# A change to a kernel

A Trainium2 kernel in raw Bass. Each change is traced through the code before it is run; then its result is given, and at the end why.

## The inputs

From the reference program:

~~~python
kernel_name = 'mk_gnn_ffn_d4_gnn_r32_3b1894'
~~~

The reference program's inputs, by name, type and shape:

~~~text
x: float32 [256, 768]
src: int32 [8192]
dst: int32 [8192]
edge_type_34: int32 [8192]
L0_gnn_W1: float32 [768, 6144]
L0_gnn_a_src1: float32 [8, 768]
L0_gnn_a_dst1: float32 [8, 768]
L0_gnn_b1: float32 [6144]
L0_gnn_W2: float32 [6144, 768]
L0_gnn_a_src2: float32 [1, 768]
L0_gnn_a_dst2: float32 [1, 768]
L0_gnn_b2: float32 [768]
L0_ffn_fc1_w: float32 [96, 768]
L0_ffn_fc1_b: float32 [96]
L0_ffn_fc2_w: float32 [768, 96]
L0_ffn_fc2_b: float32 [768]
L0_ffn_gate_pair: float32 [6, 2, 768]
L0_ffn_atom_in_w: float32 [5, 96, 768]
L0_ffn_atom_in_b: float32 [5, 96]
L0_ffn_atom_out_w: float32 [5, 768, 96]
L0_ffn_atom_out_b: float32 [5, 768]
L0_ffn_balance_bias: float32 [6, 2]
L1_gnn_W1: float32 [768, 6144]
L1_gnn_a_src1: float32 [8, 768]
L1_gnn_a_dst1: float32 [8, 768]
L1_gnn_b1: float32 [6144]
L1_gnn_W2: float32 [6144, 768]
L1_gnn_a_src2: float32 [1, 768]
L1_gnn_a_dst2: float32 [1, 768]
L1_gnn_b2: float32 [768]
L1_ffn_W1: float32 [512, 768]
L1_ffn_b1: float32 [512]
L1_ffn_W2: float32 [768, 512]
L1_ffn_b2: float32 [768]
L1_ffn_Wo: float32 [768, 768]
L1_ffn_bo: float32 [768]
L1_ffn_gamma: float32 [768]
L1_ffn_beta: float32 [768]
L2_gnn_W: float32 [768, 768]
L2_gnn_b: float32 [768]
L2_ffn_router_w: float32 [768, 8]
L2_ffn_router_b: float32 [8]
L2_ffn_w1: float32 [8, 768, 64]
L2_ffn_w2: float32 [8, 768, 64]
L2_ffn_w3: float32 [8, 64, 768]
L3_gnn_W_rel: float32 [34, 768, 768]
L3_gnn_W_root: float32 [768, 768]
L3_gnn_b_rgcn: float32 [768]
L3_gnn_W_gcn: float32 [768, 768]
L3_gnn_b_gcn: float32 [768]
L3_ffn_Wr: float32 [768, 8]
L3_ffn_br: float32 [8]
L3_ffn_W1: float32 [8, 768, 96]
L3_ffn_b1: float32 [8, 96]
L3_ffn_W2: float32 [8, 96, 768]
L3_ffn_b2: float32 [8, 768]
L3_ffn_ln_g: float32 [768]
L3_ffn_ln_b: float32 [768]
~~~

## The kernel

This version passes the check below. Parts that the changes do not touch are left out, as marked.

~~~python
from contextlib import ExitStack, contextmanager
import numpy as np
import concourse.bass as bass
from concourse import mybir
FP32 = mybir.dt.float32
BF16 = mybir.dt.bfloat16
FP32R = mybir.dt.float32r
INT32 = mybir.dt.int32
UINT32 = mybir.dt.uint32
ALU = mybir.AluOpType
ACT = mybir.ActivationFunctionType
AX = mybir.AxisListType
P = 128
N = 256
M = N // P
D = 768
K = D // P
E = 8192
ET = E // P
G = 4
RING = 3
HEADS = 8
REL = 34
HALF = D // 2
NONE = -1.0e30
LN_EPS = 1e-5
DUMP = REL * N
ROWS = DUMP + 2 * N
NCLS, ATOMS, FH = 6, 5, 96
INNER = 512
# ... lines 31 to 33 left out
    def __init__(self, eng, sem):
        self.eng, self.sem, self.base, self.n = eng, sem, 0, 0
    def __call__(self, ins):
        ins.then_inc(self.sem, 1)
        self.n += 1
        self.eng.wait_ge(self.sem, self.base + self.n)
    @contextmanager
    def loop(self, first, last, each):
        before = self.n
        with self.eng.Fori(first, last) as i:
            self.base, self.n = (i - first) * each + before, 0
            yield i
            assert self.n == each, self.n
        self.base, self.n = 0, before + (last - first) * each
def gnn_ffn_kernel(nc, t):
    ctx = ExitStack()
    with ctx:
        def sb(name, shape, dt=FP32):
            return ctx.enter_context(nc.sbuf_tensor(name, shape, dt))
        def sem(name):
            return ctx.enter_context(nc.semaphore(name))
# ... lines 55 to 59 left out
        xT_lo = sb("xT_lo", [P, K, N], FP32R)
        h_hi = sb("h_hi", [P, M, D], FP32R)
        h_lo = sb("h_lo", [P, M, D], FP32R)
        hid_hi = sb("hid_hi", [P, K, N], FP32R)
        hid_lo = sb("hid_lo", [P, K, N], FP32R)
        z_b = sb("z_b", [P, K, N])
        h_sb = z_b[:, :, :].rearrange("p (m a) n -> p m (a n)", m=M)
        neg_b = sb("neg_b", [P, K, N])
        xn = neg_b[:, :, :].rearrange("p (m a) n -> p m (a n)", m=M)
# ... lines 69 to 115 left out
        rstd = sb("rstd", [P, M])
        gp = h_sb[0:NCLS, :, :]
        bb = sb("bb", [NCLS, 2])
        gate = sb("gate", [NCLS, 40])
# ... lines 120 to 130 left out
        def batches(buf):
            return buf[:, 0:RING * G * N // 2].bitcast(BF16).rearrange("p (a g n) -> p a g n", a=RING, g=G)
        all_src, all_dst = batches(spare), batches(a_bc[:, :, :].rearrange("p a n -> p (a n)"))
        hrow = prob[0:FH + 1, 0, :]
        bank = [ctx.enter_context(nc.psum_tensor(f"bank{i}", [P, 512], FP32)) for i in range(8)]
        table = nc.dram_tensor("table", (ROWS, N), FP32, kind="Internal").ap()
# ... lines 137 to 142 left out
        ld_mid, ld_gate = sem("ld_mid"), sem("ld_gate")
# ... lines 144 to 153 left out
        ln_var, ln_std, ln_xn, ln_t, ln_high, ln_low = [sem("ln_" + s) for s in ("var", "std", "xn", "t", "high", "low")]
        h_mm, h_kept, h_high, h_low = sem("h_mm"), sem("h_kept"), sem("h_high"), sem("h_low")
        scored, src_row, masked, exped, normed = [sem(s) for s in ("scored", "src_row", "masked", "exped", "normed")]
        aT_mm, aT_high, aT_low = sem("aT_mm"), sem("aT_high"), sem("aT_low")
# ... lines 158 to 169 left out
        def nth(c):
            return c - 1 if c < C_GAT[1] else c - 3
        NTH_GAT = (0, 18)
        SHAPES = {C_FFN0: (P, (3, 3), (ATOMS + 1) * FH), C_FFN0 + 1: (FH + 1, (3, 3), D), C_FFN1: (P, (3, 3), INNER),
                  C_FFN1 + 1: (P, (3, 1), D), C_FFN2: (P, (3, 3), INNER), C_FFN2 + 1: (P, (3, 3), INNER),
                  C_FFN2 + 2: (P, (3, 1), D), C_FFN3 + 1: (HID3 + 1, (3, 3), D), C_FFN3 + 2: (HID3 + 1, (1, 1), D)}
        WHOLE = (P, (3, 3), D)
        def used(c):
            return c + 3
        NCONST = 7
        LD_MID = {1: 16 * 3, 2: 16 * 6, 3: 16 * 11}
        def row_tiles(dram, n):
            return dram.rearrange("(k p) n -> p k n", p=n)
        def flat(ap):
            return ap.rearrange("p a b -> p (a b)")
        NODE_BANKS = [[(3, 0, 512, 0), (5, 0, 256, 512)], [(6, 0, 512, 0), (7, 0, 256, 512)]]
        SUM_BANKS = [[(0, 0, 512, 0), (2, 0, 256, 512)], [(1, 0, 512, 0), (2, 256, 512, 512)]]
        HT3 = [[flat(ap[0:HID3 + 1, 2 * j:2 * j + 2, :]) for ap in (hid_hi, hid_lo)] for j in range(3)] + \
              [[ap[0:HID3 + 1, 0, 0:512] for ap in (h_hi, h_lo)]]
        ZT = [flat(ap[0:FH + 1, 2:6, :])[:, 0:ATOMS * P] for ap in (hid_hi, hid_lo)]
        REL_A = [alpha, prob]
        REL_T = [(hid_hi, hid_lo), (xT_hi, xT_lo)]
# ... lines 192 to 197 left out
            def load(n, dram, shape=WHOLE):
                rows_, tiles, cols = shape
                for p in range(2):
                    sp.wait_ge(w_high[p], n)
                    sp.wait_ge(w_low[p], n)
                    sp.dma_start(w_in[0:rows_, p, 0:tiles[p], 0:cols],
                                 row_tiles(dram, rows_)[:, p * tiles[0]:p * tiles[0] + tiles[p], :]).then_inc(w_full[p], 16)
            def load_chunk(c, dram):
                load(nth(c), dram, SHAPES.get(c, WHOLE))
            def gat(layer):
                w1, w2, n0 = t[f"L{layer}_gnn_W1"], t[f"L{layer}_gnn_W2"], NTH_GAT[layer]
                load(n0 + 1, w1[:, 0:D])
                if layer == 0:
                    sp.wait_ge(zeroed, 1)
                    sp.dma_start(table.rearrange("(p t) n -> p t n", p=P),
                                 zrow[:, :].unsqueeze(1).to_broadcast([P, ROWS // P, N])).then_inc(cleared, 16)
                with sp.Fori(0, HEADS - 1) as h:
                    load(h * 2 + (n0 + 2), w1[:, bass.ds((h + 1) * D, D)])
                    load(h * 2 + (n0 + 3), w2[bass.ds(h * D, D), :])
                load(n0 + 2 * HEADS, w2[(HEADS - 1) * D:HEADS * D, :])
# ... lines 218 to 240 left out
        def _(pool):
# ... lines 242 to 256 left out
            pool.iota(iota[:, :], pattern=[[1, N]], base=0, channel_multiplier=0,
                      allow_small_or_imprecise_dtypes=True).then_inc(consts, 1)
            pool.iota(pcol[:, :], pattern=[[0, 1]], base=DUMP, channel_multiplier=1,
                      allow_small_or_imprecise_dtypes=True).then_inc(consts, 1)
            pool.iota(iota8[:, :], pattern=[[1, 8]], base=-8, channel_multiplier=0,
                      allow_small_or_imprecise_dtypes=True).then_inc(consts, 1)
            def low(n, half, shape=WHOLE):
                rows_, tiles, cols = shape
                pool.wait_ge(w_high[1], n + 1)
                pool.tensor_tensor(w_lo[0:rows_, half, 3:3 + tiles[1], 0:cols], w_in[0:rows_, 1, 0:tiles[1], 0:cols],
                                   w_hi[0:rows_, half, 3:3 + tiles[1], 0:cols].bitcast(FP32), ALU.subtract).then_inc(w_low[1], 1)
            def low_chunk(c):
                low(nth(c), c % 2, SHAPES.get(c, WHOLE))
            def index(b):
                pool.wait_ge(e_added, b * (16 * G) + 16)
                pool.wait_ge(b_first, b + 1)
                step(pool.tensor_tensor(row_f[:, :], spill[:, bass.ds(b * G, G)], first[:, :], ALU.mult))
                step(pool.tensor_tensor(row_f[:, :], row_f[:, :], key[:, bass.ds(b * G, G)], ALU.add))
                pool.sem_inc(b_turn, 1)
                step(pool.tensor_copy(row_i[:, :], row_f[:, :]))
                pool.sem_inc(b_taken, 1)
            def add(b, g):
                pool.wait_ge(b_kept, b * 2 + (g // 2 + 1))
                pool.wait_ge(e_added, b * (16 * G) + (16 * g + 16))
                pool.sem_inc(b_turn, 1)
                pool.indirect_dma_start(
                    out=table, out_offset=bass.IndirectOffsetOnAxis(ap=row_i[:, g:g + 1], axis=0),
                    in_=rows[:, g, :], in_offset=None, compute_op=ALU.add).then_inc(e_added, 16)
            def batch(b):
                index(b)
                for g in range(G):
                    add(b, g)
            def gat(layer):
                c0, n0, b0 = C_GAT[layer], NTH_GAT[layer], layer * HEADS
                def head(h):
                    low(h * 2 + (n0 + 2), 0)
                    batch(h + (b0 - 1))
                    low(h * 2 + (n0 + 3), 1)
                for half in range(2):
                    low(n0 + 2 + half, half)
                with step.loop(1, HEADS - 1, 3) as h:
                    head(h)
                low(n0 + 2 * HEADS, 1)
                low_chunk(c0 + 18)
                batch(HEADS - 2 + b0)
                low_chunk(c0 + 19)
                batch(HEADS - 1 + b0)
# ... lines 304 to 307 left out
            pool.indirect_dma_start(
                out=table, out_offset=bass.IndirectOffsetOnAxis(ap=dump_i[:, :], axis=0),
                in_=zrow[:, :], in_offset=None, compute_op=ALU.add).then_inc(e_added, 16)
            gat(0)
            low(NTH_GAT[1] + 1, 0)
# ... lines 313 to 321 left out
        def _(pe):
            def mm(out, lhsT, rhs, start=True, stop=True, **kw):
                return pe.matmul(out, lhsT, rhs, start=start, stop=stop, **kw)
            def mm3(outs, lhsT, start, stop, **kw):
                for a in range(2):
                    for out, rhs in outs:
                        for b in range(2 - a):
                            last = mm(out, lhsT[a], rhs[b], start and a + b == 0, stop and a == 1, **kw)
                return last
            def part(hi, lo, *idx):
                return hi[idx], lo[idx]
            def weights(n):
                for p in range(2):
                    pe.wait_ge(w_low[p], n + 1)
            def chunk(c):
                weights(nth(c))
            def seed(banks):
                for b in banks:
                    last = mm(bank[b][:, :], zero[:, 0:P], zero[:, :], True, False, skip_group_check=True)
                return last
            def transposed(i):
                for m in range(M):
                    pe.wait_ge(ln_xn, 2 * i + m + 1)
                    for j in range(3):
                        for k in (2 * j, 2 * j + 1):
                            last = pe.transpose(bank[3 + j][:, (k % 2) * N + m * P:(k % 2) * N + (m + 1) * P],
                                                xn[:, m, k * P:(k + 1) * P], ident[:, :])
                        if m == M - 1:
                            last.then_inc(ln_t, 1)
                pe.wait_ge(ln_low, 3 * i + 3)
            def nodes(m, banks, lhs, rhs):
                n = len(lhs)
                for k in range(n):
                    last = mm3([(bank[b][:, c0:c1], rhs(k, o, o + c1 - c0)) for (b, c0, c1, o) in banks[m]],
                               lhs[k], k == 0, k == n - 1)
                return last
            def add(m, lhs, rhs, end=False):
                n = len(lhs)
                for k in range(n):
                    last = mm3([(bank[b][:, c0:c1], rhs(k, o, o + c1 - c0)) for (b, c0, c1, o) in SUM_BANKS[m]],
                               lhs[k], False, end and k == n - 1, skip_group_check=True)
                return last
            def node_tile(hi, lo, m, ks):
                return [(hi[:, k, m * P:(m + 1) * P], lo[:, k, m * P:(m + 1) * P]) for k in range(ks)]
            def of_w(half, rows_=P):
                return lambda k, c0, c1: (w_hi[0:rows_, half, k, c0:c1], w_lo[0:rows_, half, k, c0:c1])
            def of_h(sm, c0, c1):
                return h_hi[:, sm, c0:c1], h_lo[:, sm, c0:c1]
            def batch_keys(b):
                pe.wait_ge(b_hot, b + 1)
                for g in range(G):
                    last = mm(bank[7][:, g * P:(g + 1) * P], ones[:, :], kdiag[:, g, :])
                last.then_inc(b_key, 1)
            def batch_rows(b, j, to=7):
                pe.wait_ge(b_same, b + 1)
                if j == 1 and to == 7:
                    pe.wait_ge(b_kept, b * 2 + 1)
                for g in range(2):
                    last = mm(bank[to][:, g * N:(g + 1) * N], same[:, 2 * j + g, :], osrc[:, 2 * j + g, :])
                last.then_inc(b_rows, 1)
            def spread(u):
                pe.wait_ge(scored, u + 1)
                for m in range(M):
                    last = mm(bank[7][:, m * P:(m + 1) * P], scal[:, m:m + 1].to_broadcast([P, P]), ident[:, :])
                last.then_inc(src_row, 1)
            def turn(u):
                pe.wait_ge(normed, u + 1)
                for sm in range(M):
                    for m in range(M):
                        last = pe.transpose(bank[7][:, sm * N + m * P:sm * N + (m + 1) * P], alpha[:, m, sm * P:(sm + 1) * P], ident[:, :])
                last.then_inc(aT_mm, 1)
            def parts_kept(u):
                pe.wait_ge(aT_low, u + 1)
                pe.wait_ge(h_low, u + 1)
            def gat(layer, between=lambda: None):
                c0, n0, b0 = C_GAT[layer], NTH_GAT[layer], layer * HEADS
                def up(h, n, first=False):
                    for m, banks in ((0, (5, 6)), (1, (3, 4))):
                        if not first:
                            pe.wait_ge(z_kept, (h + HEADS * layer) * 3 + (-2 if m == 0 else 0))
                        if m == 1:
                            between() if first else batch_rows(h + (b0 - 1), 0)
                        for k in range(K):
                            if m == 0 and k % 3 == 0:
                                pe.wait_ge(w_low[k // 3], n + 1)
                            last = mm3([(bank[banks[j]][:, 0:HALF], part(w_hi, w_lo, slice(0, P), 0, k, slice(j * HALF, (j + 1) * HALF)))
                                        for j in range(2)],
                                       part(xT_hi, xT_lo, slice(0, P), k, slice(m * P, (m + 1) * P)), k == 0, k == K - 1)
                        last.then_inc(*((h_mm, 1) if m == 0 else (w_used, 2 if first else 1)))
                    if not first:
                        batch_rows(h + (b0 - 1), 1)
                def down(h, n, i0, i1, last_head=False):
                    for i in range(i0, i1):
                        m, k = i // K, i % K
                        if m == 0 and k % 2 == 0:
                            pe.wait_ge(hid_low, (h + HEADS * layer) * 3 + (k // 2 + 1))
                        if m == 0 and k % 3 == 0:
                            pe.wait_ge(w_low[k // 3], n + 1)
                        last = mm3([(bank[b][:, c0_:c1], of_w(1)(k, o, o + c1 - c0_)) for (b, c0_, c1, o) in SUM_BANKS[m]],
                                   part(hid_hi, hid_lo, slice(0, P), k, slice(m * P, (m + 1) * P)), False,
                                   last_head and k == K - 1, skip_group_check=True)
                    if i1 == M * K:
                        last.then_inc(w_used, 2 if last_head else 1)
                def attend(h):
                    for j, b in enumerate((5, 3, 4)):
                        for k in (2 * j, 2 * j + 1):
                            for sm in range(M):
                                last = mm3([(bank[b][:, (k % 2) * N:(k % 2 + 1) * N], part(aT_hi, aT_lo, slice(0, P), sm))],
                                           of_h(sm, k * P, (k + 1) * P), sm == 0, sm == M - 1)
                        last.then_inc(att_mm, 1)
                up(0, n0 + 1, True)
                pe.wait_ge(*((e_mask, 1) if layer == 0 else (b_kept, 2 * b0)))
                seed((0, 1, 2))
                spread(9 * layer)
                turn(9 * layer)
                parts_kept(9 * layer)
                attend(0)
                with pe.Fori(1, HEADS) as h:
                    batch_keys(h + (b0 - 1))
                    up(h, h * 2 + n0)
                    down(h - 1, h * 2 + (n0 + 1), 0, 3)
                    pe.wait_ge(b_kept, h * 2 + 2 * b0)
                    spread(h + 9 * layer)
# ... lines 445 to 449 left out
                batch_keys(HEADS - 1 + b0)
                down(HEADS - 1, n0 + 2 * HEADS, 0, M * K, True)
                pe.wait_ge(b_same, HEADS + b0)
                spread(HEADS + 9 * layer)
                pe.wait_ge(h_high, (HEADS + 9 * layer) * 4 + 4)
                for j in range(2):
                    batch_rows(HEADS - 1 + b0, j, to=j)
# ... lines 457 to 464 left out
            def count():
                def count_batch(b, a):
                    pe.wait_ge(e_hot, b + 1)
                    for g in range(G):
                        for m in range(M):
                            last = mm(bank[0][:, m * N:(m + 1) * N], all_dst[:, a, g, m * P:(m + 1) * P], all_src[:, a, g, :],
                                      False, False, skip_group_check=True)
                    last.then_inc(e_used, 1)
                with pe.Fori(0, ET // G // RING) as i:
                    for a in range(RING):
                        count_batch(i * RING + a, a)
                for a in range(ET // G % RING):
                    count_batch(ET // G // RING * RING + a, a)
                mm(bank[0][:, :], zero[:, 0:P], zero[:, :], False, True, skip_group_check=True).then_inc(e_cnt, 1)
            gat(0, count)
            transposed(1)
# ... lines 481 to 500 left out
            def columns(count, half, hi, lo, ks, first_bank, marks):
                for c in range(count):
                    for k in range(ks):
                        last = mm3([(bank[first_bank + c // 2][:, (c % 2) * N:(c % 2 + 1) * N], part(hi, lo, slice(0, P), k))],
                                   of_w(half)(k, c * P, (c + 1) * P), k == 0, k == ks - 1)
                    if c % 2:
                        last.then_inc(marks[c // 2], 1)
# ... lines 508 to 521 left out
            def gcn(s, half, c):
                chunk(c)
                nodes(0, NODE_BANKS, node_tile(xT_hi, xT_lo, 0, K), of_w(half)).then_inc(g_mm, 1)
                nodes(1, NODE_BANKS, node_tile(xT_hi, xT_lo, 1, K), of_w(half)).then_inc(w_used, 1)
                pe.wait_ge(e_cntT_low, 1)
                pe.wait_ge(g_low, 2 * s + 2)
                for m in range(M):
                    nodes(m, NODE_BANKS, [part(cntT_hi, cntT_lo, slice(0, P), sm, slice(m * P, (m + 1) * P)) for sm in range(M)],
                          of_h).then_inc(g_out, 1)
            def router(s):
                pe.wait_ge(rw_low, s - 1)
                for m in range(M):
                    for k in range(K):
                        last = mm3([(bank[6][:, m * 8:(m + 1) * 8], part(rw_hi, rw_lo, slice(0, P), slice(k * 8, (k + 1) * 8)))],
                                   part(xT_hi, xT_lo, slice(0, P), k, slice(m * P, (m + 1) * P)), k == 0, k == K - 1)
                last.then_inc(f_mm[s], 1)
# ... lines 538 to 564 left out
            def turn_rel(r, half):
                pe.wait_ge(r_norm, r + 1)
                for sm in range(M):
                    for m in range(M):
                        last = pe.transpose(bank[7][:, sm * N + m * P:sm * N + (m + 1) * P], REL_A[half][:, m, sm * P:(sm + 1) * P], ident[:, :])
                last.then_inc(r_t, 1)
            def mean(r):
                pe.wait_ge(r_tlow, r + 1)
                for j in range(3):
                    for k in (2 * j, 2 * j + 1):
                        for sm in range(M):
                            last = mm3([(bank[3 + j][:, (k % 2) * N:(k % 2 + 1) * N], part(aT_hi, aT_lo, slice(0, P), sm))],
                                       of_h(sm, k * P, (k + 1) * P), sm == 0, sm == M - 1)
                    last.then_inc(r_mm, 1)
            def relation(r, half, ahead=True, end=False):
                if ahead:
                    turn_rel(r + 1, 1 - half)
                pe.wait_ge(r_low, r * 3 + 3)
                weights(r + nth(C_REL))
                add(0, node_tile(*REL_T[half], 0, K), of_w(half), end)
                if ahead:
                    mean(r + 1)
                add(1, node_tile(*REL_T[half], 1, K), of_w(half), end).then_inc(w_used, 1)
# ... lines 588 to 593 left out
            relation(REL - 2, 0)
            relation(REL - 1, 1, False, True)
            transposed(7)
            gcn(1, 0, C_GCN3)
# ... lines 598 to 613 left out
            for m in range(M):
                last = nodes(m, NODE_BANKS, [[ap[:, (e % 2) * N + m * P:(e % 2) * N + (m + 1) * P] for ap in HT3[e // 2]] for e in range(EXP3)],
                             lambda e, a, b: of_w(e // K, HID3 + 1)(e if e < K else (e - K) * 3, a, b))
                last.then_inc(w_used, 1)
        @block.scalar
        def _(act):
# ... lines 620 to 626 left out
            def row_bc(out, dram, mark):
                act.dma_start(out, dram.partition_broadcast(P)).then_inc(mark, 16)
            def load_heads(layer, h):
                for j, a in enumerate(("a_src1", "a_dst1")):
                    row_bc(a_bc[:, j, :], t[f"L{layer}_gnn_{a}"][bass.ds(h, 1), :].rearrange("a n -> (a n)"), ld_a)
            def load_last(layer):
                for j, a in enumerate(("a_src2", "a_dst2")):
                    row_bc(a_bc[:, j, :], t[f"L{layer}_gnn_{a}"][0, :], ld_a)
            def keep(out, ps, mark, func=ACT.Copy, **kw):
                act.activation(out, ps, func, **kw).then_inc(mark, 1)
            def high(n, free, half, shape=WHOLE):
                rows_, tiles, cols = shape
                act.wait_ge(w_used, free)
                for p in range(2):
                    act.wait_ge(w_full[p], n * 16)
                    keep(w_hi[0:rows_, half, 3 * p:3 * p + tiles[p], 0:cols], w_in[0:rows_, p, 0:tiles[p], 0:cols], w_high[p])
            def high_chunk(c):
                high(nth(c), used(c - 2), c % 2, SHAPES.get(c, WHOLE))
            deviations = [0]
            def deviation(*tiles):
                for m in tiles:
                    deviations[0] += 1
                    act.wait_ge(ln_var, deviations[0])
                    keep(std[:, m:m + 1], mv[:, m, 1:2], ln_std, ACT.Sqrt, bias=LN_EPS)
            def transposed(i):
                for j in range(3):
                    act.wait_ge(ln_t, 3 * i + j + 1)
                    keep(flat(xT_hi[:, 2 * j:2 * j + 2, :]), bank[3 + j][:, :], ln_high)
            def attend(u, ahead):
                act.wait_ge(masked, u + 1)
                for m in range(M):
                    keep(prob[:, m, :], score[:, m, :], exped, ACT.Exp, bias=small[:, m:m + 1])
                ahead()
                act.wait_ge(aT_mm, u + 1)
                keep(flat(aT_hi[:, :, :]), bank[7][:, :], aT_high)
            def batch_rows(b, j, at=7):
                if j == 0:
                    act.wait_ge(e_added, b * (16 * G) + 16)
                act.wait_ge(b_rows, b * 2 + (j + 1))
                keep(flat(rows[:, 2 * j:2 * j + 2, :]), bank[at][:, :], b_kept)
            def gat(layer, after):
                c0, n0, b0 = C_GAT[layer], NTH_GAT[layer], layer * HEADS
                def head(h, ahead, first_head=False, last_head=False):
                    u = h + 9 * layer
                    for m, banks in ((0, (5, 6)), (1, (3, 4))):
                        if m == 0:
                            act.wait_ge(h_mm, h + (HEADS * layer + 1))
                        else:
                            act.wait_ge(w_used, h * 2 + used(c0))
                        for out, mark in ((h_sb, h_kept), (h_hi, h_high)):
                            for j in range(2):
                                keep(out[:, m, j * HALF:(j + 1) * HALF], bank[banks[j]][:, 0:HALF], mark)
                        if not first_head:
                            batch_rows(h + (b0 - 1), m)
                    if not last_head:
                        high(h * 2 + (n0 + 2), h * 2 + (c0 + 3), 0)
                    attend(u, ahead)
                    n2 = n0 + 2 * HEADS if last_head else h * 2 + (n0 + 3)
                    if last_head:
                        high(n2, h * 2 + (c0 + 4), 1)
                    a = (h + HEADS * layer) * 3
                    for j, b in enumerate((5, 3, 4)):
                        act.wait_ge(att_mm, a + (j + 1))
                        for k in (2 * j, 2 * j + 1):
                            last = act.activation(z_b[:, k, :], bank[b][:, (k % 2) * N:(k % 2 + 1) * N], ACT.Identity,
                                                  bias=b1_head[:, k:k + 1])
                        last.then_inc(z_kept, 1)
                    for j in range(3):
                        act.wait_ge(z_neg, a + (j + 1))
                        keep(neg_b[:, 2 * j:2 * j + 2, :], neg_b[:, 2 * j:2 * j + 2, :], z_exp, ACT.Exp)
                    if not last_head:
                        high(n2, h * 2 + (c0 + 4), 1)
                    for j in range(3):
                        act.wait_ge(elu, a + (j + 1))
                        keep(hid_hi[:, 2 * j:2 * j + 2, :], neg_b[:, 2 * j:2 * j + 2, :], hid_high)
                head(0, lambda: load_heads(layer, 1), first_head=True)
                with act.Fori(1, HEADS - 1) as h:
                    head(h, lambda: load_heads(layer, h + 1))
                head(HEADS - 1, lambda: load_last(layer), last_head=True)
                high(nth(c0 + 18), c0 + 17, 0, SHAPES.get(c0 + 18, WHOLE))
                act.wait_ge(w_used, used(c0 + 17))
                for out, mark in ((h_sb, h_kept), (h_hi, h_high)):
                    for m in range(M):
                        for (b, c0_, c1, o) in SUM_BANKS[m]:
                            keep(out[:, m, o:o + c1 - c0_], bank[b][:, c0_:c1], mark)
                attend(HEADS + 9 * layer, after)
                high_chunk(c0 + 19)
            deviation(0, 1)
            transposed(0)
            high(1, 1, 0)
            act.wait_ge(ld_const, 16 * 6)
            act.wait_ge(e_cnt, 1)
            load_heads(0, 0)
            gat(0, lambda: load_heads(1, 0))
            act.dma_start(gp[:, :, :], t["L0_ffn_gate_pair"]).then_inc(ld_gate, 16)
            deviation(0, 1)
            transposed(1)
            for j in range(2):
                batch_rows(HEADS * 1 - 1, j, at=j)
            row_bc(bias_bc[:, :], t["L1_gnn_b2"], ld_bias)
            act.wait_ge(f_dve[0], 1)
            keep(gate[:, 8:11], gate[:, 0:3], f_act[0], ACT.Sqrt)
            act.wait_ge(f_dve[0], 2)
            keep(gate[:, 24:26], gate[:, 22:24], f_act[0], ACT.Exp)
            act.wait_ge(f_mm[0], 1)
            keep(hrow[0:FH, :], bank[3][0:FH, 0:N], f_act[0], ACT.Gelu, bias=sbias[0:FH, 0:1])
            act.wait_ge(w_used, used(C_FFN0))
            for a in range(ATOMS):
                keep(hat[0:FH, a * NCLS:(a + 1) * NCLS], bank[4][0:FH, a * NCLS:(a + 1) * NCLS], f_act[0], ACT.Gelu,
                     bias=sbias[0:FH, a + 1:a + 2])
            act.wait_ge(f_dve[0], 4)
            keep(hid_hi[0:FH + 1, 0, :], hrow, f_act[0])
            act.wait_ge(f_dve[0], 6)
            keep(ZT[0], zt, f_act[0])
            high(NTH_GAT[1] + 1, used(C_GAT[1] - 2), 0)
            deviation(0, 1)
            transposed(2)
            gat(1, lambda: None)
            deviation(0, 1)
            transposed(3)
            for j in range(2):
                batch_rows(HEADS * 2 - 1, j, at=j)
            row_bc(hbias_bc[:, :], t["L1_ffn_bo"], ld_mid)
            row_bc(gamma_bc[:, :], t["L1_ffn_gamma"], ld_mid)
            row_bc(beta_bc[:, :], t["L1_ffn_beta"], ld_mid)
            row_bc(bias_bc[:, :], t["L2_gnn_b"], ld_bias)
            for c in range(INNER // P):
                act.wait_ge(*((f_mm[1], 1) if c < 2 else (w_used, used(C_FFN1))))
                for out in (z_b, hid_hi):
                    keep(out[:, c, :], bank[3 + c // 2][:, (c % 2) * N:(c % 2 + 1) * N], f_act[1], ACT.Relu,
                         bias=sbias[:, 6 + c:7 + c])
            high_chunk(C_FFN1 + 2)
            act.wait_ge(e_cntT, 1)
            keep(flat(cntT_hi[:, :, :]), bank[1][:, :], e_cntT_high)
            act.wait_ge(e_deg, 1)
            keep(sd[:, :], deg[:, :], e_std, ACT.Sqrt)
            for c in range(K):
                act.wait_ge(*((f_mm[1], 2 + c // 2) if c < 4 else (w_used, used(C_FFN1 + 1))))
                for out in (neg_b, xT_hi):
                    keep(out[:, c, :], bank[5 + c // 2][:, (c % 2) * N:(c % 2 + 1) * N], f_act[1], ACT.Identity,
                         bias=sbias[:, 10 + c:11 + c])
            high_chunk(C_GCN2)
            deviation(0, 0, 1, 1)
            high_chunk(C_FFN2)
            def gcn(s, c):
                act.wait_ge(e_dinv, 1)
                for m in range(M):
                    act.wait_ge(*((g_mm, s + 1) if m == 0 else (w_used, used(c))))
                    for out, mark in ((h_sb, g_kept), (h_hi, g_high)):
                        for (b, c0, c1, o) in NODE_BANKS[m]:
                            keep(out[:, m, o:o + c1 - c0], bank[b][:, c0:c1], mark, scale=dinv[:, m:m + 1])
# ... lines 778 to 798 left out
            for m in range(M):
                act.wait_ge(*((f_mm[2], 4) if m == 0 else (w_used, used(C_FFN2 + 2))))
                for (b, c0, c1, o) in NODE_BANKS[m]:
                    keep(outb[:, m, o:o + c1 - c0], bank[b][:, c0:c1], f_act[2])
            deviation(0, 1)
            transposed(6)
            keep(h_hi[:, :, :], xn[:, :, :], x_high)
            act.wait_ge(e_added, 16 * ET + 16)
            def load_counts(r, half):
                act.dma_start(ct[:, half, :, :], table[bass.ds(r * N, N), :].rearrange("(m p) n -> p m n", p=P))\
                   .then_inc(ld_ct[half], 16)
# ... lines 810 to 836 left out
            act.wait_ge(f_dve[3], 2)
            keep(h_sb[:, :, :], h_sb[:, :, :], f_act[3], ACT.Gelu_apprx_tanh)
            high_chunk(C_FFN3 + 2)
            for j in range(4):
                act.wait_ge(f_mm[3], 3 + j)
                keep(HT3[j][0], bank[3 + j][0:HID3 + 1, :], f_act[3])
            deviation(0, 1)
        @block.vector
        def _(dve):
            step = Steps(dve, dve_step)
            add_, mul, mx = ALU.add, ALU.mult, ALU.max
            def tt(out, a, b, op):
                return dve.tensor_tensor(out, a, b, op)
            def ts(out, a, s1, op0, s2=None, op1=None):
                return dve.tensor_scalar(out, a, s1, s2, op0, op1) if op1 is not None else dve.tensor_scalar(out, a, s1, None, op0)
            def dot(out, a, b, acc, op0=mul, op1=add_):
                return dve.tensor_tensor_reduce(out=out, in0=a, in1=b, scale=1.0, scalar=0.0, op0=op0, op1=op1, accum_out=acc)
            def low_of(out, whole, high_, mark):
                tt(out, whole, high_.bitcast(FP32), ALU.subtract).then_inc(mark, 1)
            def low(n, half, shape=WHOLE):
                rows_, tiles, cols = shape
                dve.wait_ge(w_high[0], n + 1)
                low_of(w_lo[0:rows_, half, 0:tiles[0], 0:cols], w_in[0:rows_, 0, 0:tiles[0], 0:cols],
                       w_hi[0:rows_, half, 0:tiles[0], 0:cols], w_low[0])
            def low_chunk(c):
                low(nth(c), c % 2, SHAPES.get(c, WHOLE))
            moments_taken = [0]
            def moments(buf, m):
                for j in range(2):
                    last = dve.bn_stats(stats[:, m, j, :], buf[:, m, j * HALF:(j + 1) * HALF])
                step(last)
                dve.bn_aggr(mv[:, m, :], flat(stats[:, m, :, :])).then_inc(ln_var, 1)
                moments_taken[0] += 1
                dve.wait_ge(ln_std, moments_taken[0])
                step(dve.reciprocal(rstd[:, m:m + 1], std[:, m:m + 1]))
            def normalise(m):
                moments(x_sb, m)
                ts(xn[:, m, :], x_sb[:, m, :], mv[:, m, 0:1], ALU.subtract, rstd[:, m:m + 1], mul).then_inc(ln_xn, 1)
            def transposed(i):
                for j in range(3):
                    dve.wait_ge(ln_high, 3 * i + j + 1)
                    low_of(flat(xT_lo[:, 2 * j:2 * j + 2, :]), bank[3 + j][:, :], flat(xT_hi[:, 2 * j:2 * j + 2, :]), ln_low)
            def turned(i, bias=None):
                dve.wait_ge(ln_xn, 2 * i + 2)
                transposed(i)
                if bias is not None:
                    dve.wait_ge(ld_bias, 16 * (bias + 1))
                    for m in range(M):
                        last = tt(x_sb[:, m, :], x_sb[:, m, :], bias_bc[:, :], add_)
                    step(last)
            def scores(u, layer, ahead):
                dve.wait_ge(ld_a, u * 32 + 32)
                for j, m in ((0, 0), (1, 0), (0, 1), (1, 1)):
                    dve.wait_ge(h_kept, u * 4 + (2 * m + 2))
                    last = dot(junk[:, :], h_sb[:, m, :], a_bc[:, j, :], scal[:, 2 * j + m:2 * j + m + 1])
                    if (j, m) == (0, 1):
                        last.then_inc(scored, 1)
                        dve.wait_ge(scored, u + 1)
                    else:
                        step(last)
                dve.wait_ge(h_high, u * 4 + 4)
                low_of(h_lo[:, :, :], h_sb[:, :, :], h_hi[:, :, :], h_low)
                dve.wait_ge(src_row, u + 1)
                for m in range(M):
                    last = ts(score[:, m, :], bank[7][:, 0:N], scal[:, 2 + m:3 + m], add_)
                step(last)
                step(dve.scalar_tensor_tensor(flat(leaky[:, :, :]), flat(score[:, :, :]), 0.2, flat(score[:, :, :]), mul, mx))
                step(tt(flat(score[:, :, :]), flat(leaky[:, :, :]), flat(mask[:, :, :]), add_))
                dve.tensor_reduce(small[:, 0:M], score[:, :, :], AX.X, mx, negate=True).then_inc(masked, 1)
                ahead()
                for m in range(M):
                    dve.wait_ge(exped, u * 2 + m + 1)
                    last = dot(leaky[:, m, :], prob[:, m, :], cnt[:, layer, m, :], small[:, 2 + m:3 + m])
                step(last)
                if layer == 1:
                    step(ts(small[:, 2:4], small[:, 2:4], 1e-16, add_))
                step(dve.reciprocal(small[:, 4:6], small[:, 2:4]))
                for m in range(M):
                    last = ts(alpha[:, m, :], leaky[:, m, :], small[:, 4 + m:5 + m], mul)
                last.then_inc(normed, 1)
                dve.wait_ge(aT_high, u + 1)
                low_of(flat(aT_lo[:, :, :]), bank[7][:, :], flat(aT_hi[:, :, :]), aT_low)
            def batch_firsts(b):
                dve.wait_ge(b_key, b + 1)
                for g in range(G):
                    last = dve.tensor_scalar(same[:, g, :], bank[7][:, g * P:(g + 1) * P], key[:, bass.ds(b * G + g, 1)], None, ALU.is_equal)
                last.then_inc(b_same, 1)
                dve.wait_ge(b_same, b + 1)
                tt(kdiag[:, :, :], same[:, :, :], tril[:, :].unsqueeze(1).to_broadcast([P, G, P]), mul).then_inc(b_tri, 1)
                dve.wait_ge(b_tri, b + 1)
                dve.wait_ge(b_taken, b + 1)
                dve.tensor_reduce(first[:, :], kdiag[:, :, :], AX.X, mx).then_inc(b_first, 1)
            def gat(layer):
                c0, n0 = C_GAT[layer], NTH_GAT[layer]
                step(ts(flat(mask[:, :, :]), flat(cnt[:, layer, :, :]), 0.0, ALU.is_equal, NONE, mul))
                def head(h, first_head=False, last_head=False):
                    b = h + HEADS * layer
                    step(dve.tensor_copy(b1_head[:, :], b1c[:, layer, bass.ds(h * K, K)]))
                    scores(h + 9 * layer, layer, lambda: None if first_head or last_head else low(h * 2 + (n0 + 2), 0))
                    if first_head:
                        low(n0 + 2, 0)
                    for g in range(G):
                        dve.tensor_scalar(osrc[:, g, :], iota[:, :], edge_f[:, 0, bass.ds(b * G + g, 1)], None, ALU.is_equal)
                        last = dve.tensor_scalar(kdiag[:, g, :], ident[:, :], key[:, bass.ds(b * G + g, 1)], None, mul)
                    last.then_inc(b_hot, 1)
                    if last_head:
                        low(n0 + 2 * HEADS, 1)
                    a = (h + HEADS * layer) * 3
                    for j in range(3):
                        dve.wait_ge(z_kept, a + (j + 1))
                        ts(flat(neg_b[:, 2 * j:2 * j + 2, :]), flat(z_b[:, 2 * j:2 * j + 2, :]), 0.0, ALU.min).then_inc(z_neg, 1)
                    for j in range(3):
                        dve.wait_ge(z_exp, a + (j + 1))
                        dve.scalar_tensor_tensor(flat(neg_b[:, 2 * j:2 * j + 2, :]), flat(neg_b[:, 2 * j:2 * j + 2, :]), -1.0,
                                                 flat(z_b[:, 2 * j:2 * j + 2, :]), add_, mx).then_inc(elu, 1)
                    if not last_head:
                        batch_firsts(b)
                    for j in range(3):
                        dve.wait_ge(hid_high, a + (j + 1))
                        low_of(hid_lo[:, 2 * j:2 * j + 2, :], neg_b[:, 2 * j:2 * j + 2, :], hid_hi[:, 2 * j:2 * j + 2, :], hid_low)
                    if last_head:
                        batch_firsts(b)
                    else:
                        low(h * 2 + (n0 + 3), 1)
                head(0, first_head=True)
                with step.loop(1, HEADS - 1, 9 + layer) as h:
                    head(h)
                head(HEADS - 1, last_head=True)
                low_chunk(c0 + 18)
                scores(HEADS + 9 * layer, layer, lambda: None)
                low_chunk(c0 + 19)
                for m in range(M):
                    dve.wait_ge(att2_mm, 2 * layer + m + 1)
                    step(to_stream(m))
                    normalise(m)
            def to_stream(m):
                for (b, c0, c1, o) in NODE_BANKS[m]:
                    last = tt(x_sb[:, m, o:o + c1 - c0], x_sb[:, m, o:o + c1 - c0], bank[b][:, c0:c1], add_)
                return last
            dve.wait_ge(consts, NCONST)
            dve.wait_ge(ld_x, 16)
            for m in range(M):
                normalise(m)
            turned(0, bias=0)
            low(1, 0)
            dve.wait_ge(ld_edge, 48)
            step(dve.tensor_copy(edge_f[:, :, :], edge_i[:, :, :]))
            step(dve.scalar_tensor_tensor(key[:, :], edge_f[:, 2, :], float(N), edge_f[:, 1, :], mul, add_))
            step(ts(spill[:, :], key[:, :], -1.0, mul, pcol[:, 0:1], add_))
            def one_hot(b, a):
                dve.wait_ge(e_used, b + 1)
                for g in range(G):
                    for j, out in ((0, all_src), (1, all_dst)):
                        last = dve.tensor_scalar(out[:, a, g, :], iota[:, :], edge_f[:, j, bass.ds(b * G + g, 1)], None, ALU.is_equal)
                last.then_inc(e_hot, 1)
            with dve.Fori(0, ET // G // RING) as i:
                for a in range(RING):
                    one_hot(i * RING + a, a)
            for a in range(ET // G % RING):
                one_hot(ET // G // RING * RING + a, a)
            dve.wait_ge(e_cnt, 1)
            for j in range(2):
                last = dve.tensor_copy(flat(cnt[:, j, :, :]), bank[0][:, :])
            step(last)
            for m in range(M):
                last = tt(cnt[:, 0, m, m * P:(m + 1) * P], cnt[:, 0, m, m * P:(m + 1) * P], ident[:, :], add_)
            last.then_inc(e_mask, 1)
            dve.wait_ge(e_mask, 1)
            dve.wait_ge(ld_const, 16 * 6)
            gat(0)
            turned(1)
            cls = xn[0:NCLS, 0, :]
            dve.wait_ge(ld_const, 16 * 6)
            dve.wait_ge(ld_gate, 16)
            step(dot(junk[0:NCLS, :], cls, cls, gate[:, 0:1]))
            for r in range(2):
                step(dot(junk[0:NCLS, :], gp[:, r, :], gp[:, r, :], gate[:, 1 + r:2 + r]))
                last = dot(junk[0:NCLS, :], cls, gp[:, r, :], gate[:, 3 + r:4 + r])
                if r == 0:
# ... lines 1016 to 1022 left out
            step(tt(gate[:, 20:22], gate[:, 20:22], bb[:, :], add_))
            step(dve.tensor_reduce(gate[:, 19:20], gate[:, 20:22], AX.X, mx, negate=True))
            ts(gate[:, 22:24], gate[:, 20:22], gate[:, 19:20], add_).then_inc(f_dve[0], 1)
            dve.wait_ge(f_act[0], 2)
# ... lines 1027 to 1039 left out
            dve.wait_ge(f_act[0], 4 + ATOMS)
            low_of(hid_lo[0:FH + 1, 0, :], hrow, hid_hi[0:FH + 1, 0, :], f_dve[0])
            dve.wait_ge(f_mm[0], 2)
            for d, n0, dn, s0, ds_, cnt_, r in [(3, 0, 2, 0, 1, 3, 0), (4, 1, 2, 0, 1, 3, 0)] + \
# ... lines 1044 to 1048 left out
            dve.wait_ge(f_act[0], 5 + ATOMS)
            low_of(ZT[1], zt, ZT[0], f_dve[0])
            low(NTH_GAT[1] + 1, 0)
            dve.wait_ge(f_mm[0], 3)
# ... lines 1053 to 1059 left out
            def plus_beta():
                for m in range(M):
                    last = tt(x_sb[:, m, :], x_sb[:, m, :], beta_bc[:, :], add_)
                step(last)
            def affine_out(m, bias):
                for (b, c0, c1, o) in NODE_BANKS[m]:
                    if bias:
                        last = tt(h_sb[:, m, o:o + c1 - c0], bank[b][:, c0:c1], hbias_bc[:, o:o + c1 - c0], add_)
                    else:
                        last = dve.tensor_copy(h_sb[:, m, o:o + c1 - c0], bank[b][:, c0:c1])
                step(last)
                moments(h_sb, m)
                step(dve.scalar_tensor_tensor(h_sb[:, m, :], h_sb[:, m, :], mv[:, m, 0:1], gamma_bc[:, :], ALU.subtract, mul))
                return dve.scalar_tensor_tensor(x_sb[:, m, :], h_sb[:, m, :], rstd[:, m:m + 1], x_sb[:, m, :], mul, add_)
            turned(3)
            for j in range(2):
                dve.wait_ge(f_act[1], 4 * j + 4)
                low_of(hid_lo[:, 2 * j:2 * j + 2, :], z_b[:, 2 * j:2 * j + 2, :], hid_hi[:, 2 * j:2 * j + 2, :], f_dve[1])
            low_chunk(C_FFN1 + 2)
            dve.tensor_reduce(deg[:, :], cnt[:, 0, :, :], AX.X, add_).then_inc(e_deg, 1)
            dve.wait_ge(e_cntT_high, 1)
            low_of(flat(cntT_lo[:, :, :]), bank[1][:, :], flat(cntT_hi[:, :, :]), e_cntT_low)
            dve.wait_ge(e_std, 1)
            dve.reciprocal(dinv[:, :], sd[:, :]).then_inc(e_dinv, 1)
            for j in range(3):
                dve.wait_ge(f_act[1], 8 + 4 * j + 4)
                low_of(xT_lo[:, 2 * j:2 * j + 2, :], neg_b[:, 2 * j:2 * j + 2, :], xT_hi[:, 2 * j:2 * j + 2, :], f_dve[1])
            low_chunk(C_GCN2)
            dve.wait_ge(ld_mid, LD_MID[1])
            plus_beta()
            for m in range(M):
                dve.wait_ge(*((f_mm[1], 4) if m == 0 else (w_used, used(C_FFN1 + 2))))
                step(affine_out(m, True))
                normalise(m)
            def gcn_low(s):
                for m in range(M):
                    dve.wait_ge(g_kept, 4 * s + 2 * m + 2)
                    dve.wait_ge(g_high, 4 * s + 2 * m + 2)
                    low_of(h_lo[:, m, :], h_sb[:, m, :], h_hi[:, m, :], g_low)
                dve.wait_ge(rw_high, s + 1)
                low_of(rw_lo[:, :], rw[:, :], rw_hi[:, :], rw_low)
            def gcn_out(s):
                for m in range(M):
                    dve.wait_ge(g_out, 2 * s + m + 1)
                    for (b, c0, c1, o) in NODE_BANKS[m]:
                        xs = x_sb[:, m, o:o + c1 - c0]
                        last = dve.scalar_tensor_tensor(xs, bank[b][:, c0:c1], dinv[:, m:m + 1], xs, mul, add_)
                    step(last)
                    normalise(m)
# ... lines 1109 to 1114 left out
            def bc(ap):
                return ap.to_broadcast([P, M, 8])
            i8 = iota8[:, :].unsqueeze(1).to_broadcast([P, M, 8])
            def first_max(p, o):
                step(dve.tensor_reduce(lg[:, o, :, 0], lg[:, p, :, :], AX.X, mx))
                step(tt(lg[:, o + 1, :, :], lg[:, p, :, :], bc(lg[:, o, :, 0:1]), ALU.is_equal))
                step(tt(lg[:, o + 1, :, :], lg[:, o + 1, :, :], i8, mul))
                step(dve.tensor_reduce(lg[:, o + 2, :, 0], lg[:, o + 1, :, :], AX.X, ALU.min))
                step(tt(lg[:, o + 3, :, :], i8, bc(lg[:, o + 2, :, 0:1]), ALU.is_equal))
            def route(s):
                dve.wait_ge(f_mm[s], 1)
                step(tt(lg[:, 0, :, :], bank[6][:, 0:M * 8].rearrange("p (m e) -> p m e", m=M),
                        rb[:, :].unsqueeze(1).to_broadcast([P, M, 8]), add_))
                step(dve.tensor_reduce(lg[:, 15, :, 0], lg[:, 0, :, :], AX.X, mx))
                tt(lg[:, 1, :, :], lg[:, 0, :, :], bc(lg[:, 15, :, 0:1]), ALU.subtract).then_inc(f_dve[s], 1)
                dve.wait_ge(f_act[s], 1)
                step(dve.tensor_reduce(lg[:, 15, :, 1], lg[:, 2, :, :], AX.X, add_))
                step(dve.reciprocal(lg[:, 15, :, 2], lg[:, 15, :, 1]))
                step(tt(lg[:, 3, :, :], lg[:, 2, :, :], bc(lg[:, 15, :, 2:3]), mul))
# ... lines 1134 to 1146 left out
            for j in range(2):
                dve.wait_ge(f_act[2], 4 + j)
                low_of(flat(hid_lo[:, 2 * j:2 * j + 2, :]), bank[3 + j][:, :], flat(hid_hi[:, 2 * j:2 * j + 2, :]), f_dve[2])
            low_chunk(C_ROOT)
            for m in range(M):
# ... lines 1152 to 1155 left out
            dve.wait_ge(x_high, 1)
            low_of(h_lo[:, :, :], xn[:, :, :], h_hi[:, :, :], x_low)
            def shares(half, landed):
                dve.wait_ge(ld_ct[half], landed)
                step(dve.tensor_reduce(small[:, 0:M], ct[:, half, :, :], AX.X, add_))
                step(ts(small[:, 2:4], small[:, 0:M], 1.0, mx))
                step(dve.reciprocal(small[:, 4:6], small[:, 2:4]))
                for m in range(M):
                    last = ts(REL_A[half][:, m, :], ct[:, half, m, :], small[:, 4 + m:5 + m], mul)
                last.then_inc(r_norm, 1)
            shares(0, 16)
            with step.loop(0, REL // 2, 6) as i:
                for half in range(2):
                    dve.wait_ge(r_thigh, i * 2 + (half + 1))
                    low_of(flat(aT_lo[:, :, :]), bank[7][:, :], flat(aT_hi[:, :, :]), r_tlow)
                    low(i * 2 + (nth(C_REL) + half), half)
                    shares(1 - half, i * 16 + (16 + 16 * half))
                    for j in range(3):
                        dve.wait_ge(r_high, i * 6 + (3 * half + j + 1))
                        low_of(flat(REL_T[half][1][:, 2 * j:2 * j + 2, :]), bank[3 + j][:, :],
                               flat(REL_T[half][0][:, 2 * j:2 * j + 2, :]), r_low)
            low_chunk(C_GCN3)
# ... lines 1178 to 1199 left out
            for m in range(M):
                dve.wait_ge(*((f_mm[3], 2) if m == 0 else (w_used, used(C_FFN3))))
                for (b, c0, c1, o) in NODE_BANKS[m]:
                    last = tt(h_sb[:, m, o:o + c1 - c0], bank[b][:, c0:c1], hbias_bc[:, o:o + c1 - c0], add_)
            last.then_inc(f_dve[3], 1)
            dve.wait_ge(f_act[3], 2)
            for m in range(M):
                dve.tensor_copy(ge[:, m, :, HID3], lg[:, 14, m, :])
                last = tt(ge[:, m, :, 0:HID3], h_sb[:, m, :].rearrange("p (e h) -> p e h", e=EXP3),
                          lg[:, 14, m, :].unsqueeze(2).to_broadcast([P, EXP3, HID3]), mul)
            last.then_inc(f_dve[3], 1)
            low_chunk(C_FFN3 + 2)
            for j in range(4):
                dve.wait_ge(f_act[3], 3 + j)
                low_of(HT3[j][1], bank[3 + j][0:HID3 + 1, :], HT3[j][0], f_dve[3])
            plus_beta()
            for m in range(M):
                dve.wait_ge(w_used, used(C_FFN3 + 1 + m))
                affine_out(m, False).then_inc(out_ready, 1)
                dve.wait_ge(out_ready, m + 1)
def kernel(**inputs):
# ... lines 1221 to 1224 left out
    def put(name, v):
        arrays[name] = np.ascontiguousarray(v)
# ... lines 1227 to 1239 left out
    put("ffn0_in", np.concatenate([a["L0_ffn_fc1_w"].T, a["L0_ffn_atom_in_w"].transpose(2, 0, 1).reshape(D, -1)], 1))
    put("ffn0_bias", np.concatenate([a["L0_ffn_fc1_b"][None], a["L0_ffn_atom_in_b"]], 0).T)
    put("ffn0_out", np.concatenate([a["L0_ffn_fc2_w"].T, a["L0_ffn_fc2_b"][None]] +
                                   [v for d in range(ATOMS) for v in (a["L0_ffn_atom_out_w"][d].T, a["L0_ffn_atom_out_b"][d][None])], 0))
    put("L1_ffn_W1", a["L1_ffn_W1"].T)
    put("L1_ffn_W2", a["L1_ffn_W2"].T)
# ... lines 1246 to 1251 left out
    put("L3_ffn_b1", a["L3_ffn_b1"].reshape(-1))
    put("ffn3_out", np.concatenate([a["L3_ffn_W2"], a["L3_ffn_b2"][:, None, :]], 1).reshape(-1, D))
    nc = bacc.Bacc("TRN2", target_bir_lowering=False, num_devices=1)
    t = {}
    for name, v in arrays.items():
        t[name] = nc.dram_tensor(name, v.shape, mybir.dt.from_np(v.dtype), kind="ExternalInput").ap()
    t["out"] = nc.dram_tensor("out", (N, D), FP32, kind="ExternalOutput").ap()
# ... lines 1259 to 1262 left out
~~~

## The check

Each version is built for the chip and then run in the instruction-level simulator with its race detector on. The run must end, and the outputs must be finite and agree with the reference within bounds. A version can fail by a data race, a semaphore race, a deadlock, NaN or inf, wrong values, a read of memory that it has not written, or a refusal by the build. The simulator fills memory that was never written with NaN and refuses most reads of bytes that still belong to an earlier tile.

## Change 1, to the kernel above

~~~diff
--- before.py
+++ after.py
@@ -392,7 +392,7 @@
                 last.then_inc(aT_mm, 1)
             def parts_kept(u):
                 pe.wait_ge(aT_low, u + 1)
-                pe.wait_ge(h_low, u + 1)
+                pe.wait_ge(h_low, u * 2 + 2)
             def gat(layer, between=lambda: None):
                 c0, n0, b0 = C_GAT[layer], NTH_GAT[layer], layer * HEADS
                 def up(h, n, first=False):
@@ -718,6 +718,7 @@
             act.wait_ge(e_cnt, 1)
             load_heads(0, 0)
             gat(0, lambda: load_heads(1, 0))
+            act.wait_ge(h_low, 2 * (HEADS + 1))
             act.dma_start(gp[:, :, :], t["L0_ffn_gate_pair"]).then_inc(ld_gate, 16)
             deviation(0, 1)
             transposed(1)
@@ -884,9 +885,14 @@
                     for m in range(M):
                         last = tt(x_sb[:, m, :], x_sb[:, m, :], bias_bc[:, :], add_)
                     step(last)
-            def scores(u, layer, ahead):
+            def scores(u, layer, ahead, together=False):
                 dve.wait_ge(ld_a, u * 32 + 32)
-                for j, m in ((0, 0), (1, 0), (0, 1), (1, 1)):
+                def h_parts(m):
+                    dve.wait_ge(h_high, u * 4 + (2 * m + 2))
+                    low_of(h_lo[:, m, :], h_sb[:, m, :], h_hi[:, m, :], h_low)
+                for j, m in ((0, 0), (0, 1), (1, 0), (1, 1)) if together else ((0, 0), (1, 0), (0, 1), (1, 1)):
+                    if not together and (j, m) == (0, 1):
+                        h_parts(0)
                     dve.wait_ge(h_kept, u * 4 + (2 * m + 2))
                     last = dot(junk[:, :], h_sb[:, m, :], a_bc[:, j, :], scal[:, 2 * j + m:2 * j + m + 1])
                     if (j, m) == (0, 1):
@@ -894,8 +900,6 @@
                         dve.wait_ge(scored, u + 1)
                     else:
                         step(last)
-                dve.wait_ge(h_high, u * 4 + 4)
-                low_of(h_lo[:, :, :], h_sb[:, :, :], h_hi[:, :, :], h_low)
                 dve.wait_ge(src_row, u + 1)
                 for m in range(M):
                     last = ts(score[:, m, :], bank[7][:, 0:N], scal[:, 2 + m:3 + m], add_)
@@ -903,6 +907,8 @@
                 step(dve.scalar_tensor_tensor(flat(leaky[:, :, :]), flat(score[:, :, :]), 0.2, flat(score[:, :, :]), mul, mx))
                 step(tt(flat(score[:, :, :]), flat(leaky[:, :, :]), flat(mask[:, :, :]), add_))
                 dve.tensor_reduce(small[:, 0:M], score[:, :, :], AX.X, mx, negate=True).then_inc(masked, 1)
+                if together:
+                    h_parts(0)
                 ahead()
                 for m in range(M):
                     dve.wait_ge(exped, u * 2 + m + 1)
@@ -914,6 +920,7 @@
                 for m in range(M):
                     last = ts(alpha[:, m, :], leaky[:, m, :], small[:, 4 + m:5 + m], mul)
                 last.then_inc(normed, 1)
+                h_parts(1)
                 dve.wait_ge(aT_high, u + 1)
                 low_of(flat(aT_lo[:, :, :]), bank[7][:, :], flat(aT_hi[:, :, :]), aT_low)
             def batch_firsts(b):
@@ -963,7 +970,7 @@
                     head(h)
                 head(HEADS - 1, last_head=True)
                 low_chunk(c0 + 18)
-                scores(HEADS + 9 * layer, layer, lambda: None)
+                scores(HEADS + 9 * layer, layer, lambda: None, together=True)
                 low_chunk(c0 + 19)
                 for m in range(M):
                     dve.wait_ge(att2_mm, 2 * layer + m + 1)
~~~

### Trace

1. The diff in order.
 - `parts_kept(u)`: the PE wait on `h_low` goes from `u + 1` to `u * 2 + 2`.
 - ScalarE stream after `gat(0, ...)`: a new `act.wait_ge(h_low, 2 * (HEADS + 1))` before the DMA into `gp`.
 - `scores`: gains `together` and an inner `h_parts(m)`, which waits `h_high` and writes `h_lo[:, m, :]` from `h_sb[:, m, :]` and `h_hi[:, m, :]`, adding 1 to `h_low`. The dot order depends on `together`.
 - The whole-tile `low_of` and its wait on `h_high >= u * 4 + 4` are removed.
 - `h_parts(0)` runs before the (0, 1) dot, or after `masked` if `together`. `h_parts(1)` runs after `normed`.
 - The closing `scores` call of each layer passes `together=True`.

2. Count of `h_low`. Formerly there was one increment per `scores` call; now there are two, from `h_parts(0)` and `h_parts(1)`, on both settings of `together`. Calls are u = 0..7 and u = 8 in layer 0, then u = 9..16 and u = 17 in layer 1. After u = 0 the count is 2, after u = 4 it is 10, after u = 8 it is 18, after u = 17 it is 36. `parts_kept` wants 2, 10, 18 and 36 at those points. Only VectorE raises it, in its strict FIFO, so 2u+2 means both halves of u are done. The counts agree. The calls of `parts_kept` inside the loop and for the closing attention fall partly in left-out lines (`gat` is partly left out); the printed head 0 uses `parts_kept(9 * layer)`.

3. Does `h_parts(m)` see the right `h_hi` and `h_sb`? In a head, ScalarE writes for m = 0 two halves of `h_sb` (mark `h_kept`), then two of `h_hi` (mark `h_high`), then the same for m = 1. `h_high >= 4u + 2` therefore means `h_hi[:, 0]` is whole, and 4u+4 means m = 1 is. In the closing pass the order is `h_sb` m0, m1, then `h_hi` m0, m1, two bank pieces each, so 4u+2 again covers m = 0. Example u = 8: base 32, waits 34 and 36. The `h_sb` half is covered too, since ScalarE raises `h_high` after the `h_sb` writes of that m, and the dots have waited `h_kept` for it anyway.

4. Is `h_lo[:, 0, :]` now written too early, while PE still reads the previous head's copy? The write of head h follows `h_high >= 4u + 2`, raised by ScalarE after `act.wait_ge(h_mm, ...)`. `h_mm` is raised by the last matmul of `up(h)` for m = 0, which PE issues after `attend(h - 1)`. The Trainium skill states that MATMULs start and complete in program order, so those reads are done. `h_hi` itself is overwritten on the same evidence. For u = 8 ScalarE waits `w_used >= used(c0 + 17)`, after the last `down`, hence after `attend(7)`. For u = 9, layer 1's `up(0)` follows layer 0's closing matmuls. Ordered.

5. `h_parts(1)` now reads `h_sb` late, and `h_sb` is a view of `z_b`. Who overwrites it? In a head ScalarE writes `z_b[:, k, :]` after `act.wait_ge(att_mm, a + (j + 1))`. `att_mm` comes from PE's `attend`, which follows `parts_kept(u)`, and that needs `h_low >= 2u + 2`. Both reads are done first. The old order, whole `h_lo` before `masked`, is not needed by this chain.

6. The closing attention has no `z_b` write of that kind, so what comes next? In layer 0 it is `act.dma_start(gp[:, :, :], ...)`, and `gp = h_sb[0:NCLS, :, :]`. ScalarE's last evidence about VectorE there would be `aT_mm`, which follows `normed`, and `h_parts(1)` is now behind `normed`. Without a wait this would race. The added `act.wait_ge(h_low, 2 * (HEADS + 1))` is 18, exactly the total after u = 8, and the DMA is issued by the same sequencer after the wait. That closes it. In layer 1 the next printed ScalarE writes of `z_b` are the `ACT.Relu` keeps, which wait `f_mm[1]`, a PE mark after the closing attention that consumed `h_lo`; `parts_kept(17)` is expected in left-out lines, and the diff leaves those unchanged.

7. Can the added waits form a cycle? VectorE for a normal head: dots (0,0), (1,0), then `h_high >= 4u + 2`. ScalarE raises that before its `batch_rows(..., 0)`, so no dependence on a later VectorE step appears. Then `scored`, PE `spread`, `masked`, ScalarE exp, `normed`, `h_parts(1)` on 4u+4. ScalarE raised that before entering `attend`, which had to run for `exped`. PE's `turn` needs only `normed`; `aT_high` needs only `aT_mm`. PE then waits `aT_low` and `h_low`, and both come from VectorE with nothing pending on PE. The new ScalarE wait for 18 sits after ScalarE has served `exped` and `aT_high` for u = 8. No cycle.

8. Does the reordered `together` loop break `scored` or the step counts? The order is (0,0) stepped, (0,1) raising `scored` and waited, (1,0) and (1,1) stepped. `spread` reads `scal[:, 0:1]` and `scal[:, 1:2]`, which are index 2j+m for j = 0; both are complete at `scored`. The score `ts` reads `scal[:, 2:4]` after the two later steps. Starting `spread` sooner writes bank 7, which VectorE reads only after `src_row`; the closing PE code first waits `b_same`, so the last key reads of bank 7 are over. `step.loop(1, HEADS - 1, 9 + layer)`: copy 1, dots 3, score 1, leaky 1, mask 1, sum 1, reciprocal 1 make 9, and layer 1 adds one. `h_parts` does not use `step`, so the assertion holds.

9. The removed wait `h_high >= 4u + 4` stood before `src_row`. Did anything after it lean on that? The next operations touch bank 7, `scal`, `score` and `leaky`, none written under `h_high`. `a_bc` is refilled only after `masked`, and all four dots still precede `masked`. `junk` and `small` keep their order. PE's `batch_rows(..., to=j)` waits `h_high` by itself and writes banks 0 and 1, which `h_parts` does not read.

10. Legality. `h_parts` is a `tensor_tensor` on [128, 768] SBUF slices, both inputs starting at partition 0, with a bitcast of the `h_hi` slice as `gcn_low` builds. No pool growth. The conditional in the `for` header is valid Python, and `u * 2 + 2` is affine in the loop register like the existing `u * 4 + 4`.

11. Weighing. No fault is found in the printed lines. The riskiest new access is the late read of `h_sb[:, 1, :]` by `h_parts(1)` at u = 8 against the `gp` DMA, closed by the added wait for 18; in ordinary heads it is closed by `parts_kept`. The remaining doubt is the left-out PE lines of `gat`. The forecast is a pass.

Verdict before the run: it passes the check (chance of passing: 91 in 100).

### Result

The version passed the check.

## Why change 1 passed

A near version failed with a data race:

~~~text
RaceCondition: Single-core race (core 0)
WRITE(z_b) without proper synchronization with prior op READ(z_b) which is DVE instruction #566, but this WRITE is only synchronized with DVE instructions through #565. The current op is SDMA packets on HWDGE queue of Activation (qActDynamicHW) engines 0,1,2,3,4,5 (#27 on engine 0).
Prior Instruction I-4870 : DVE TensorTensor wait:S[h_high]>=36 out=[dt.float32r@h_lo_set+768:[[1536, 128], [1, 768]]] in=[dt.float32@z_b_set+768:[[1536, 128], [1, 768]], dt.float32@h_hi_set+768:[[1536, 128], [1, 768]]] op=AluOpType.subtract  update:S[h_low]++1
[cut]
~~~

From that version to this one:

~~~diff
--- before.py
+++ after.py
@@ -719,4 +719,5 @@
             load_heads(0, 0)
             gat(0, lambda: load_heads(1, 0))
+            act.wait_ge(h_low, 2 * (HEADS + 1))
             act.dma_start(gp[:, :, :], t["L0_ffn_gate_pair"]).then_inc(ld_gate, 16)
             deviation(0, 1)
~~~

The place most likely to break is the second half of the split. `h_parts(1)` now reads `h_sb[:, 1, :]` after `normed`, and `gp` is `h_sb[0:NCLS, :, :]`, a view of `z_b`. After the closing attention (u = 8), ScalarE's latest evidence about VectorE is `aT_mm`, which PE raises after `normed`. That does not cover the subtract behind it. The line that does is `act.wait_ge(h_low, 2 * (HEADS + 1))`: nine calls of `scores` in layer 0, two increments each, give 18, so the DMA into `gp` is issued only after both reads.

The near version lacks only that line. Its message names a VectorE TensorTensor that waits `h_high` >= 36 (8 * 4 + 4), reads `z_b` and `h_hi` at offset 768 and raises `h_low`: this is `h_parts(1)` at u = 8. The write is a DMA on the Activation queue, synchronised only through #565, while the read is #566. In the kernel before the change the whole subtract stood before `masked`, and ScalarE's `attend` waits for `masked`.

The deciding rule comes from code and message: a DMA must be ordered after the last reader of the bytes it overwrites. In ordinary heads `parts_kept` at `u * 2 + 2` precedes the printed `attend(0)`; the later calls are left out.

The trace in hindsight. The forecast was right. Step 6 decided it: it found that `aT_mm` follows `normed` while `h_parts(1)` comes after it, and closed the `gp` write with the wait for 18; the near version's message shows exactly that pair. The counts 2, 10, 18 and 36, the waits 34 and 36, and the 9 steps per loop trip recount correctly. Steps 2, 4 and 5 rest partly on left-out PE lines for heads after the first, and step 6 on the unseen `parts_kept(17)`. The pass settles those doubts for the simulator, not for the chip.

To carry over. When a read is moved later on one engine, look for every later writer of the same buffer, including DMAs through an alias of it, and check that the semaphore the writer waits on covers the moved read, directly or through other waits, and not only an instruction ahead of it.
